# A change to a kernel

A Trainium2 kernel in Tile for eight cores. Each change is traced through the code before it is run; then its result is given, and at the end why.

## The inputs

From the reference program:

~~~python
kernel_name = 'mk_macaron_d2_jaxref_r8_b801ec'
~~~

The reference program's inputs, by name, type and shape, before any split over the cores:

~~~text
L0_attn_x: bfloat16 [1, 1024, 256]
L0_attn_Wq: bfloat16 [256, 256]
L0_attn_Wk: bfloat16 [64, 256]
L0_attn_Wv: bfloat16 [64, 256]
L0_attn_Wo: bfloat16 [256, 256]
L0_ffn_w_gate: bfloat16 [256, 8]
L0_ffn_w1: bfloat16 [8, 256, 512]
L0_ffn_w3: bfloat16 [8, 256, 512]
L0_ffn_w2: bfloat16 [8, 512, 256]
L1_attn_in_proj_w: bfloat16 [10272, 256]
L1_attn_conv_w: bfloat16 [6144, 1, 4]
L1_attn_conv_b: bfloat16 [6144]
L1_attn_dt_bias: bfloat16 [32]
L1_attn_A_log: bfloat16 [32]
L1_attn_D: bfloat16 [32]
L1_attn_norm_w: bfloat16 [4096]
L1_attn_out_proj_w: bfloat16 [256, 4096]
L1_ffn_w_gate: bfloat16 [256, 1024]
L1_ffn_w_up: bfloat16 [256, 1024]
L1_ffn_w_down: bfloat16 [1024, 256]
~~~

## The kernel

This version passes the check below. Parts that the changes do not touch are left out, as marked.

~~~python
import numpy as np
import ml_dtypes
import concourse.bass as bass
from concourse import mybir
F32 = mybir.dt.float32
BF = mybir.dt.bfloat16
I32 = mybir.dt.int32
AF = mybir.ActivationFunctionType
OP = mybir.AluOpType
AX = mybir.AxisListType
ET = mybir.EngineType
GROUPS = [list(range(8))]
def input_shard_spec():
    return {}
def _tables():
    half = 4
    inv = 1.0 / (10000.0 ** (np.arange(half, dtype=np.float32) / np.float32(half)))
    ang = np.arange(1024, dtype=np.float32)[:, None] * inv[None, :].astype(np.float32)
    c, s = np.cos(ang), np.sin(ang)
    cs = np.concatenate([c, c, -s, s], axis=1).astype(np.float32)
    cs = np.concatenate([cs, cs * np.float32(8.0 ** -0.5)], axis=1)
    cs = cs.reshape(2, 8, 64, 32).transpose(1, 0, 2, 3).reshape(8, 128, 32)
# ... lines 23 to 27 left out
        slots = [2 * ((r + q) % 4) + b for q in range(4) for b in range(2)]
# ... lines 29 to 34 left out
def kernel(tc, ins, outs):
    nc = tc.nc
    V, S, PE, GP, SY = nc.vector, nc.scalar, nc.tensor, nc.gpsimd, nc.sync
# ... lines 38 to 45 left out
    cp = es.enter_context(tc.tile_pool(name="const", bufs=1))
    wp = es.enter_context(tc.tile_pool(name="work", bufs=2))
    def T(shape, dt, name):
        return cp.tile(list(shape), dt, name=name)
    ms, eps = ExitStack(), ExitStack()
    mop = ms.enter_context(tc.tile_pool(name="moew", bufs=1))
    ep = eps.enter_context(tc.tile_pool(name="ep", bufs=1))
    xall = ep.tile([128, 4, 256], BF, name="xall")
# ... lines 54 to 62 left out
    w1 = [mop.tile([128, 2, 512], BF, name=f"w1_{e}") for e in range(8)]
    w3 = [mop.tile([128, 2, 512], BF, name=f"w3_{e}") for e in range(8)]
    w2 = [mop.tile([128, 4, 256], BF, name=f"w2_{e}") for e in range(8)]
# ... lines 66 to 68 left out
    def load_slot(ws, wv, e):
        SY.dma_start(out=ws[e][:], in_=wv[bass.ds((pid + e // 2) % 4, 1), e % 2].rearrange("a p k i -> (a p) k i"))
# ... lines 71 to 84 left out
    wq_n = mop.tile([128, 2, 256], BF, name="wq_n")
    SY.dma_start(out=wq_n[:], in_=ins["L0_attn_Wq"].rearrange("(o p) e -> p o e", p=128))
    wkv_n = mop.tile([128, 256], BF, name="wkv_n")
    SY.dma_start(out=wkv_n[0:64, :], in_=ins["L0_attn_Wk"][:, :])
    SY.dma_start(out=wkv_n[64:128, :], in_=ins["L0_attn_Wv"][:, :])
    wo_n = mop.tile([128, 2, 256], BF, name="wo_n")
# ... lines 91 to 106 left out
    def hold(tile, till):
        GP.tensor_copy(out=tile, in_=till)
    def load_mid(till):
        for ws, wv in ((w1, w1v), (w3, w3v), (w2, w2v)):
            for e in (6, 7):
                hold(ws[e][0:1, 0, 0:1], till)
        for e in (6, 7):
            load_slot(w1, w1v, e)
            load_slot(w3, w3v, e)
            load_slot(w2, w2v, e)
# ... lines 117 to 148 left out
    wgx = ep.tile([128, 2, 8, 8], F32, name="wgx")
# ... lines 150 to 155 left out
    GP.memset(nhalf[:], -0.5)
    junk = T([128, 512], BF, "junk")
    GP.memset(junk[:], 0.0)
    def warm(n, psp, name, pin=True, **kw):
        w = psp.tile([128, 512], F32, name=name, **kw)
        for _ in range(n):
            i = PE.matmul(w[:], lhsT=junk[:, 0:128], rhs=junk[:], start=True, stop=True)
            if pin:
                tc.keep_in_program_order(i)
    def layernorm(x, tag):
        st = wp.tile([128, 6], F32, name=f"st_{tag}", tag="st")
        mv = wp.tile([128, 2], F32, name=f"mv_{tag}", tag="mv")
        ve = wp.tile([128, 1], F32, name=f"ve_{tag}", tag="ve")
        r = wp.tile([128, 1], F32, name=f"rs_{tag}", tag="rstd")
        V.bn_stats(out=st[:], in_=x)
        V.bn_aggr(out=mv[:], in_=st[:])
        V.tensor_scalar(out=ve[:], in0=mv[:, 1:2], scalar1=1e-5, scalar2=None, op0=OP.add)
        GP.tensor_tensor(out=r[:], in0=ve[:], in1=nhalf[:], op=OP.pow)
        xn = wp.tile([128, 256], F32, name=f"xn_{tag}", tag="xn")
        V.tensor_scalar(out=xn[:], in0=x, scalar1=mv[:, 0:1], scalar2=r[:], op0=OP.subtract, op1=OP.mult)
        return xn
    def ln_T(x, psp, tag, want_f32=False, want_lo=False, fill=0, ftag="o"):
        if fill:
            warm(fill, psp, f"warm_{tag}", tag=ftag)
        xn = layernorm(x, tag)
        tp = psp.tile([128, 2, 128], F32, name=f"lnT_{tag}", tag="misc")
        for k in range(2):
            PE.transpose(tp[:, k, :], xn[:, k * 128:(k + 1) * 128], identf[:])
        xT = wp.tile([128, 2, 128], BF, name=f"xT_{tag}", tag="xT")
        V.tensor_copy(out=xT[:], in_=tp[:])
        if want_lo:
            xTl = wp.tile([128, 2, 128], BF, name=f"xTl_{tag}", tag="xTl")
# ... lines 188 to 191 left out
        xTf = wp.tile([128, 2, 128], F32, name=f"xTf_{tag}", tag="xTf")
        S.copy(out=xTf[:], in_=tp[:])
        return xT, xTf
    wqkvT = mop.tile([128, 2, 384], BF, name="wqkvT")
    woT = mop.tile([128, 2, 256], BF, name="woT")
    def prep_att(psw):
        for k in range(2):
            t = psw.tile([128, 3, 128], BF, name=f"wqk{k}", tag="misc")
            for o in range(2):
                PE.transpose(t[:, o, :], wq_n[:, o, k * 128:(k + 1) * 128], identb[:])
            PE.transpose(t[:, 2, :], wkv_n[:, k * 128:(k + 1) * 128], identb[:])
            V.tensor_copy(out=wqkvT[:, k, :], in_=t[:].rearrange("p a b -> p (a b)"))
        t = psw.tile([128, 2, 2, 128], BF, name="wot", tag="misc")
        for k in range(2):
            for o in range(2):
                PE.transpose(t[:, k, o, :], wo_n[:, o, k * 128:(k + 1) * 128], identb[:])
        V.tensor_copy(out=woT[:], in_=t[:].rearrange("p k a b -> p k (a b)"))
    def moe(x_in, tag, extra=None):
        x_out = T([128, 256], F32, f"xmoe_{tag}")
        with tc.psum_pool(name=f"ps_moe{tag}", bufs=2, reuse_waits="tile") as psp:
            xT, xTf = ln_T(x_in, psp, f"moe{tag}", True, fill=6)
            lg = psp.tile([128, 8], F32, name=f"lg{tag}", tag="misc")
            for k in range(2):
                PE.matmul(lg[:], lhsT=xTf[:, k, :], rhs=wgf[:, k, :], start=k == 0, stop=k == 1)
            th = wp.tile([128, 8], F32, name=f"th{tag}", tag="r8a")
            S.activation(out=th[:], in_=lg[:], func=AF.Tanh, scale=1.0 / 30.0)
            nm = wp.tile([128, 1], F32, name=f"nm{tag}", tag="r1a")
            V.tensor_reduce(out=nm[:], in_=th[:], axis=AX.X, op=OP.max)
            V.tensor_scalar(out=nm[:], in0=nm[:], scalar1=-15.0, scalar2=None, op0=OP.mult)
            ex = wp.tile([128, 8], F32, name=f"ex{tag}", tag="r8b")
            sm = wp.tile([128, 1], F32, name=f"sm{tag}", tag="r1b")
            tt = wp.tile([128, 8], F32, name=f"tt{tag}", tag="r8e")
            S.activation(out=tt[:], in_=th[:], func=AF.Tanh, scale=15.0, bias=nm[:])
            dn = wp.tile([128, 8], F32, name=f"dn{tag}", tag="r8f")
# ... lines 226 to 229 left out
            gt = wp.tile([128, 8, 8], F32, name=f"gt{tag}", tag="r64a")
            eq = wp.tile([128, 8, 8], F32, name=f"eq{tag}", tag="r64b")
# ... lines 232 to 237 left out
            rk = wp.tile([128, 8], F32, name=f"rk{tag}", tag="r8c")
            V.tensor_reduce(out=rk[:], in_=gt[:], axis=AX.X, op=OP.add)
            ri = wp.tile([128, 1], F32, name=f"ri{tag}", tag="r1c")
            V.reciprocal(out=ri[:], in_=sm[:])
            V.tensor_scalar(out=rk[:], in0=rk[:], scalar1=1.5, scalar2=0.5, op0=OP.is_lt, op1=OP.mult)
            wt = wp.tile([128, 8], F32, name=f"wt{tag}", tag="r8d")
            V.scalar_tensor_tensor(out=wt[:], in0=ex[:], scalar=ri[:], in1=rk[:], op0=OP.mult, op1=OP.mult)
            for e in range(8):
                h1 = psp.tile([128, 4, 128], F32, name=f"h1_{tag}{e}", tag="h1")
                h3 = psp.tile([128, 4, 128], F32, name=f"h3_{tag}{e}", tag="h3")
# ... lines 248 to 252 left out
                sg = wp.tile([128, 4, 128], F32, name=f"sg{tag}{e}", tag="sg")
                S.activation(out=sg[:], in_=h1[:], func=AF.Silu)
                hT = wp.tile([128, 4, 128], BF, name=f"hT{tag}{e}", tag="hT")
# ... lines 256 to 258 left out
                o = psp.tile([128, 256], F32, name=f"o{tag}{e}", tag="o")
                for m in range(4):
                    PE.matmul(o[:], lhsT=hT[:, m, :], rhs=w2[e][:, m, :], start=m == 0, stop=m == 3)
                V.scalar_tensor_tensor(out=x_out[:], in0=o[:], scalar=wt[:, e:e + 1],
                                       in1=x_in if e == 0 else x_out[:], op0=OP.mult, op1=OP.add)
        return x_out
# ... lines 265 to 290 left out
    def prep_mamba():
        def win(m0):
            def go(psw):
                t = psw.tile([128, 2, 2, 128], BF, name=f"wint{m0}", tag="misc")
                for k in range(2):
                    for m in range(2):
                        PE.transpose(t[:, k, m, :], win_n[:, m0 + m, k * 128:(k + 1) * 128], identb[:])
                S.copy(out=winT[:, :, m0:m0 + 2, :], in_=t[:])
            return go
        def wdt(psw):
            t = psw.tile([128, 2, 4], BF, name="wdtt", tag="misc")
            for k in range(2):
                PE.transpose(t[:, k, :], wdt_n[:, k * 128:(k + 1) * 128], identb[0:4, 0:4])
            S.copy(out=wdtT[:], in_=t[:])
        def wout(i):
            def go(psw):
                t = psw.tile([128, 2, 128], BF, name=f"wout{i}", tag="misc")
                for o in range(2):
                    PE.transpose(t[:, o, :], wou_n[:, o, i, :], identb[:])
                S.activation(out=woutT[:, i, :], in_=t[:].rearrange("p a b -> p (a b)"), func=AF.Copy,
                             scale=nwf[:, i:i + 1])
            return go
# ... lines 313 to 320 left out
    def ffn(x_in, tag, dt=F32, extra=()):
        extra = list(extra)
        def more(n):
            for _ in range(min(n, len(extra))):
                extra.pop(0)(psp)
        x_out = T([128, 256], dt, f"xffn_{tag}")
        with tc.psum_pool(name=f"ps_ffn{tag}", bufs=2, reuse_waits="tile") as psp:
            xT, _ = ln_T(x_in, psp, f"ffn{tag}", fill=7)
            with tc.manual_schedule(engines={ET.PE, ET.DVE}):
                o = psp.tile([128, 256], F32, name=f"fo{tag}", tag="o")
                hl, Wl, al = [], [], []
                for b in range(2):
                    g = psp.tile([128, 4, 128], F32, name=f"fg{tag}{b}", tag="h1")
                    u = psp.tile([128, 4, 128], F32, name=f"fu{tag}{b}", tag="h3")
# ... lines 335 to 339 left out
                    sg = wp.tile([128, 4, 128], F32, name=f"fsg{tag}{b}", tag="sg")
                    S.activation(out=sg[:], in_=g[:], func=AF.Silu)
                    h = wp.tile([128, 4, 128], F32, name=f"fh{tag}{b}", tag="fh")
                    V.tensor_tensor(out=h[:], in0=sg[:], in1=u[:], op=OP.mult)
                    a = wp.tile([128, 4, 128], F32, name=f"fa{tag}{b}", tag="fa")
                    S.activation(out=a[:], in_=h[:], func=AF.Abs)
                    hl.append(h)
                    al.append(a)
                warm(3 if extra else 5, psp, f"warm2_{tag}", pin=False, tag="o")
                more(2)
                hs_l = []
                for b in range(2):
                    W = psp.tile([128, 4, 128], F32, name=f"fW{tag}{b}", tag="h1")
                    PE.matmul(W[:], lhsT=onesb[0:1, :], rhs=crow[:], start=True, stop=False, skip_group_check=True)
                    Wl.append(W)
                for b in range(2):
                    a, W = al[b], Wl[b]
                    gA = wp.tile([128, 3, 128], BF, name=f"fgA{tag}{b}", tag="fgA")
                    gB = wp.tile([128, 2, 128], BF, name=f"fgB{tag}{b}", tag="fgB")
                    gC = wp.tile([128, 128], BF, name=f"fgC{tag}{b}", tag="fgC")
# ... lines 360 to 369 left out
                for b in range(2):
                    hs = wp.tile([128, 4, 128], BF, name=f"fhs{tag}{b}", tag="fhs")
# ... lines 372 to 384 left out
    def moe_split():
        xn = ep.tile([128, 4, 256], F32, name="xn_e")
        xT = ep.tile([128, 2, 4, 128], BF, name="xT_e")
        xTl = ep.tile([128, 2, 4, 128], BF, name="xTl_e")
        with tc.psum_pool(name="ps_ep", bufs=2, reuse_waits="tile") as psp:
            warm(9, psp, "warm_e", pin=False, tag="o")
            tc.keep_in_program_order(S.preload_act_table_set("sqrt_and_others"))
            rs = []
            for g in range(2):
                st = ep.tile([128, 2, 6], F32, name=f"st_e{g}")
                mv = ep.tile([128, 2, 2], F32, name=f"mv_e{g}")
                r = ep.tile([128, 2], F32, name=f"rs_e{g}")
# ... lines 397 to 402 left out
            for g in range(2):
                mv, r = rs[g]
                V.reciprocal(out=r[:], in_=r[:])
                tp = psp.tile([128, 2, 2, 128], F32, name=f"tp_e{g}", tag="misc")
# ... lines 407 to 414 left out
            lg = psp.tile([128, 4, 8], F32, name="lg_e", tag="misc")
            th = ep.tile([128, 4, 8], F32, name="th_e")
            sgs = []
            def h1(e, m):
                h = psp.tile([128, 4, 128], F32, name=f"h1e{e}{m}", tag="h1")
                for g in range(2):
                    for k in range(2):
                        PE.matmul(h[:, 2 * g:2 * g + 2, :], lhsT=w1[e][:, k, m * 128:(m + 1) * 128],
                                  rhs=xT[:, k, 2 * g:2 * g + 2, :], start=k == 0, stop=k == 1)
                sg = ep.tile([128, 4, 128], BF, name=f"sge{e}{m}")
                S.activation(out=sg[:], in_=h[:], func=AF.Silu)
                sgs.append(sg)
# ... lines 427 to 435 left out
            nm = ep.tile([128, 4], F32, name="nm_e")
            V.tensor_reduce(out=nm[:], in_=th[:], axis=AX.X, op=OP.max)
            dz = ep.tile([128, 4, 8], F32, name="dz_e")
            V.tensor_tensor(out=dz[:], in0=th[:], in1=nm[:].unsqueeze(2).to_broadcast([128, 4, 8]), op=OP.subtract)
            tt = ep.tile([128, 4, 8], F32, name="tt_e")
            S.activation(out=tt[:], in_=dz[:], func=AF.Tanh, scale=15.0)
            gt = ep.tile([128, 4, 2, 8], F32, name="gt_e")
            eq = ep.tile([128, 4, 2, 8], F32, name="eq_e")
# ... lines 444 to 450 left out
            rk = ep.tile([128, 4, 2], F32, name="rk_e")
            V.tensor_reduce(out=rk[:], in_=gt[:], axis=AX.X, op=OP.add)
            V.tensor_scalar(out=rk[:], in0=rk[:], scalar1=1.5, scalar2=0.5, op0=OP.is_lt, op1=OP.mult)
            dn = ep.tile([128, 4, 8], F32, name="dn_e")
# ... lines 455 to 457 left out
            sm = ep.tile([128, 4], F32, name="sm_e")
# ... lines 459 to 461 left out
            wt = ep.tile([128, 4, 2], BF, name="wt_e")
            V.tensor_tensor(out=wt[:], in0=rk[:], in1=sm[:].unsqueeze(2).to_broadcast([128, 4, 2]), op=OP.mult)
            h1(0, 3)
            h1(1, 0)
# ... lines 466 to 468 left out
            for e in range(2):
                wb = psp.tile([128, 4, 128], F32, name=f"wb_e{e}", tag="misc")
                for i in range(4):
                    PE.matmul(wb[:, i, :], lhsT=wt[:, i, e:e + 1].to_broadcast([128, 128]), rhs=identb[:],
                              start=True, stop=True)
                wbs.append(ep.tile([128, 4, 128], BF, name=f"wbs_e{e}"))
                S.copy(out=wbs[e][:], in_=wb[:])
            h1(1, 3)
            sgw = [ep.tile([128, 4, 128], BF, name=f"sgw_e{m}") for m in range(4)]
# ... lines 478 to 480 left out
            xw1 = ep.tile([128, 2, 4, 128], BF, name="xw_e")
            xw = [xT, xw1]
            ot = [psp.tile([128, 512], F32, name=f"ot{eh}", tag="o") for eh in range(2)]
            hTs = {}
            def h3(n):
                e, m = divmod(n, 4)
                h = psp.tile([128, 4, 128], F32, name=f"h3e{n}", tag="h3")
                for k in range(2):
                    PE.matmul(h[:], lhsT=w3[e][:, k, m * 128:(m + 1) * 128], rhs=xw[e][:, k], start=k == 0, stop=k == 1)
                hT = hTs[n] = wp.tile([128, 4, 128], BF, name=f"hTe{n}", tag="hT")
                V.tensor_tensor(out=hT[:], in0=sgs[n][:], in1=h[:], op=OP.mult)
            def o(n):
                e, m = divmod(n, 4)
                for eh in range(2):
                    PE.matmul(ot[eh][:], lhsT=w2[e][:, m, eh * 128:(eh + 1) * 128],
                              rhs=hTs[n][:].rearrange("p a f -> p (a f)"), start=n == 0, stop=n == 7)
            h3(0)
            h3(1)
            V.tensor_tensor(out=xw1[:], in0=xT[:], in1=wbs[1][:].unsqueeze(1).to_broadcast([128, 2, 4, 128]), op=OP.mult)
            for n in range(8):
                o(n)
                if n < 6:
                    h3(n + 2)
            po = ep.tile([128, 8, 2, 64], BF, name="po_e")
            pr = ep.tile([128, 8, 2, 64], BF, name="pr_e")
            for eh in range(2):
                (S.copy if eh == 0 else V.tensor_copy)(out=po[:, :, eh, :],
                                                       in_=ot[eh][:].rearrange("p (s j) -> p s j", s=8))
            with tc.collective(replica_groups=GROUPS, shared_outs=[pr[:]], sems=1, stream="moe") as cc:
                (recv,) = cc.sems
                inc = cc.remote_dma_broadcast_einops(
                    pr[:].rearrange("p r k j -> p r (k j)"), po[:].rearrange("p s k j -> p s (k j)"),
                    remote_sem=recv, rearrange="R p S f -> S p R f")
                cc.wait_inc(recv, inc, acquire=[pr[:]])
            prep_att(psp)
            warm(3, psp, "warm_f", tag="h1")
            xo = psp.tile([128, 256], F32, name="xo_e", tag="h3")
            for hf in range(2):
                ps = slice(hf * 64, hf * 64 + 64)
                for k in range(2):
                    for R in range(4):
                        PE.matmul(xo[ps, k * 128:(k + 1) * 128], lhsT=pr[:, 4 * hf + R, k, :], rhs=identb[:],
                                  start=R == 0, stop=R == 3, tile_position=(0, hf * 64))
            V.tensor_tensor(out=x1[:], in0=xo[:], in1=xs[:], op=OP.add)
            order.__exit__(None, None, None)
            load_mid(pr[0:1, 0, 0, 0:1])
    moe_split()
    eps.close()
    x2 = T([128, 256], F32, "x2")
    k0m = mop.tile([128, 128], BF, name="k0m")
    kvm = mop.tile([128, 256], BF, name="kvm")
    k0a = mop.tile([128, 8, 128], BF, name="k0a")
    vka = mop.tile([128, 8, 256], BF, name="vka")
    keys = (k0a[:], vka[:, :, 128:256])
    kp = mop.tile([128, 8, 32], BF, name="kp")
    qp = mop.tile([128, 2, 4, 4, 32], BF, name="qp")
    GP.memset(kp[:], 0.0)
    GP.memset(kp[:, :, 24:25], -1.0)
    n40 = T([128, 1], F32, "n40")
    GP.memset(n40[:], -40.0)
    GP.memset(qp[:], 0.0)
    GP.memset(kvm[:, 0:128], 1.0)
    zerob = T([128, 128], BF, "zerob")
    GP.memset(zerob[:], 0.0)
    ones32 = T([128, 128], F32, "ones32")
    GP.memset(ones32[:], 1.0)
    qT = mop.tile([128, 2, 4, 128], BF, name="qT")
    gate_t = T([1, 1], BF, "gate_t")
    with tc.psum_pool(name="ps_qkv", bufs=1, reuse_waits="tile") as psp:
        tc.keep_in_program_order(S.preload_act_table_set("sqrt_and_others"))
        xT, xTl = ln_T(x1[:], psp, "att", want_lo=True, fill=7, ftag="warm")
        order = tc.manual_schedule(engines={ET.PE, ET.Activation, ET.DVE})
        order.__enter__()
        kv = psp.tile([128, 128], F32, name="kv")
        ktp = [psp.tile([128, 128], BF, name=f"ktp{s}", **({} if s else {"tag": "misc"})) for s in (1, 0)][::-1]
        qq = psp.tile([128, 256], F32, name="qq")
        for t, c in ((kv, slice(256, 384)), (qq, slice(0, 256))):
            for i, xx in enumerate((xT, xTl)):
                for k in range(2):
                    PE.matmul(t[:], lhsT=xx[:, k, :], rhs=wqkvT[:, k, c], start=i + k == 0, stop=i + k == 2)
        wb = psp.tile([128, 512], F32, name="warm_q", tag="warm")
        def fill(n):
            for _ in range(n):
                PE.matmul(wb[:], lhsT=junk[:, 0:128], rhs=junk[:], start=True, stop=True)
        rr = mop.tile([128, 40, 8], F32, name="rr")
        r2 = mop.tile([128, 40, 8], F32, name="r2")
        sq = mop.tile([128, 40, 8], F32, name="sq")
        nrm = T([128, 40], F32, "nrm")
        cq = T([128, 32], F32, "cq")
        kd = kv[:].rearrange("p (h d) -> p h d", d=8)
        qd = qq[:].rearrange("p (h d) -> p h d", d=8)
        def rope(src, lo, o, *between):
            n = src.shape[1]
            hi = lo + n
            V.tensor_tensor(out=rr[:, lo:hi, :], in0=src,
                            in1=cst[:, o:o + 8].unsqueeze(1).to_broadcast([128, n, 8]), op=OP.mult)
            V.tensor_tensor(out=r2[:, lo:hi, 0:4], in0=src[:, :, 4:8],
                            in1=cst[:, o + 8:o + 12].unsqueeze(1).to_broadcast([128, n, 4]), op=OP.mult)
            for f in between[:1]:
                f()
            V.tensor_tensor(out=r2[:, lo:hi, 4:8], in0=src[:, :, 0:4],
                            in1=cst[:, o + 12:o + 16].unsqueeze(1).to_broadcast([128, n, 4]), op=OP.mult)
            for f in between[1:]:
                f()
            V.tensor_tensor(out=rr[:, lo:hi, :], in0=rr[:, lo:hi, :], in1=r2[:, lo:hi, :], op=OP.add)
        def gather(dst, src, stream):
            with tc.collective(replica_groups=GROUPS, shared_outs=[dst[:]], sems=1, stream=stream) as cc:
                (recv,) = cc.sems
                inc = cc.remote_dma_broadcast_einops(dst[:], src, remote_sem=recv, repeat="R p f -> S p R f")
                cc.wait_inc(recv, inc, acquire=[dst[:]])
        def q_T(psp, s, **kw):
            qtp = psp.tile([128, 4, 128], BF, name=f"qtp{s}", **kw)
            for g in range(4):
                PE.transpose(qtp[:, g, :], qp[:, s, g].rearrange("p j d -> p (j d)"), identb[:])
            V.tensor_copy(out=qT[:, s], in_=qtp[:])
        def q_parts(s):
            V.tensor_copy(out=qp[:, s, :, :, 0:8], in_=qr[s])
            GP.tensor_copy(out=qp[:, s, :, :, 16:24], in_=qr[s])
            V.tensor_tensor(out=qp[:, s, :, :, 8:16], in0=qr[s], in1=qp[:, s, :, :, 0:8], op=OP.subtract)
        qr = [rr[:, s * 16:s * 16 + 16, :].rearrange("p (j g) d -> p g j d", g=4) for s in range(2)]
        S.activation(out=sq[:, 32:40, :], in_=kd[:, 0:8], func=AF.Square)
        rope(kd[:, 0:8], 32, 0)
        kr = rr[:, 32:40, :]
        V.tensor_copy(out=kp[:, :, 0:8], in_=kr)
        S.activation(out=sq[:, 0:32, :], in_=qd, func=AF.Square)
        S.copy(out=kp[:, :, 8:16], in_=kr)
        V.tensor_tensor(out=kp[:, :, 16:24], in0=kr, in1=kp[:, :, 0:8], op=OP.subtract)
        fill(3)
        for s in range(2):
            PE.transpose(ktp[s][:], kp[:, s * 4:(s + 1) * 4, :].rearrange("p j d -> p (j d)"), identb[:])
        V.tensor_reduce(out=nrm[:, 32:40], in_=sq[:, 32:40, :], axis=AX.X, op=OP.add)
        kms = psp.tile([128, 8], F32, name="kms")
        PE.matmul(kms[:], lhsT=ones32[:], rhs=nrm[:, 32:40], start=True, stop=True)
        S.copy(out=kvm[:, 0:128].rearrange("p (h d) -> p h d", d=16)[:, :, 0:8], in_=kd[:, 8:16])
        for d in (4, 2):
            GP.tensor_tensor(out=sq[:, 0:32, 0:d], in0=sq[:, 0:32, 0:d], in1=sq[:, 0:32, d:2 * d], op=OP.add)
        GP.tensor_tensor(out=nrm[:, 0:32], in0=sq[:, 0:32, 0], in1=sq[:, 0:32, 1], op=OP.add)
        def keys_out():
            V.tensor_copy(out=k0m[:], in_=ktp[0][:])
            gather(k0a, k0m[:], "k0")
        def shifts():
            V.tensor_tensor(out=cq[:].rearrange("p (h g) -> p h g", g=4),
                            in0=nrm[:, 0:32].rearrange("p (h g) -> p h g", g=4),
                            in1=kms[:].unsqueeze(2).to_broadcast([128, 8, 4]), op=OP.mult)
            S.activation(out=cq[:], in_=cq[:], func=AF.Sqrt, scale=2.56 / 1024.0)
            S.activation(out=qp[:, :, :, :, 24], in_=cq[:].rearrange("p (s j g) -> p s g j", s=2, g=4), func=AF.Relu,
                         bias=n40[:])
            S.preload_act_table_set("exp_and_others")
        rope(qd[:, 0:16], 0, 16, keys_out, shifts)
        q_parts(0)
        V.tensor_copy(out=kvm[:, 128:256], in_=ktp[1][:])
        gather(vka, kvm[:], "vk")
        fill(4)
        q_T(psp, 0)
        fill(1)
        rope(qd[:, 16:32], 16, 16)
        q_parts(1)
        order.__exit__(None, None, None)
        gate = GP.tensor_copy(out=gate_t[:], in_=qp[0:1, 1, 0, 0, 16:17])
        with tc.issue_after(gate.ins):
            load_late(vka[0:1, 0, 0:1])
    ctok = mop.tile([128, 256], BF, name="ctok")
    cT = mop.tile([128, 2, 128], BF, name="cT")
    def attend(psp, pp, tag, check=None):
        pairs = [(s, R, jj) for s in range(2) for R in range(8) for jj in range(2)]
        oc, exs = {}, {}
        def emit_sc(n):
            s, R, jj = pairs[n]
            sc = psp.tile([128, 2, 512], F32, name=f"sc{tag}{n}", tag="sc", bufs=3)
            for j2 in range(2):
                j = jj * 2 + j2
                PE.matmul(sc[:, j2, :], lhsT=keys[s][32 * j:32 * j + 32, R, :],
                          rhs=qT[32 * j:32 * j + 32, s].rearrange("p g q -> p (g q)"), start=True, stop=True)
            exs[n] = pp.tile([128, 2, 512], BF, name=f"ex{tag}{n}", tag="ex")
            S.activation(out=exs[n][:], in_=sc[:], func=AF.Exp)
        def emit_pv(n):
            s, R, jj = pairs[n]
            if R == 0 and jj == 0:
                oc[s] = psp.tile([128, 512], F32, name=f"oc{tag}{s}", tag="oc", bufs=2)
                PE.matmul(oc[s][:], lhsT=zerob[:], rhs=qT[:, s].rearrange("p g q -> p (g q)"), start=True,
                          stop=False, skip_group_check=True)
            for j2 in range(2):
                j = jj * 2 + j2
                kv = s * 4 + j
                PE.matmul(oc[s][32 * j:32 * j + 16, :], lhsT=vka[:, R, kv * 16:kv * 16 + 16],
                          rhs=exs[n][:, j2, :], start=False, stop=R == 7, tile_position=(0, 32 * j),
                          skip_group_check=True)
        tz = {}
        def norm_a(s):
            ov = oc[s][:].rearrange("p (g q) -> p g q", g=4)
            ocs = []
            for n in range(2):
                ocs.append(wp.tile([128, 2, 128], F32, name=f"ocs{tag}{s}{n}", tag=f"ocs{n}"))
                V.tensor_copy(out=ocs[n][:], in_=ov[:, 2 * n:2 * n + 2])
            tz[s] = psp.tile([128, 4, 4, 32], F32, name=f"tz{tag}{s}", tag="oc", bufs=2)
            return ocs
        def norm_t(s, ocs, g):
            PE.transpose(tz[s][:, g].rearrange("p j d -> p (j d)"), ocs[g // 2][:, g % 2, :], identf[:])
        def norm_b(s):
            rz = wp.tile([128, 4, 4], F32, name=f"rz{tag}{s}", tag="rz")
            V.reciprocal(out=rz[:], in_=tz[s][:, :, :, 8])
            V.tensor_tensor(out=ctok[:, s * 128:(s + 1) * 128].rearrange("p (j g d) -> p g j d", j=4, g=4),
                            in0=tz[s][:, :, :, 0:8], in1=rz[:].unsqueeze(3).to_broadcast([128, 4, 4, 8]), op=OP.mult)
            if check is not None:
                zg = wp.tile([128, 4, 4], F32, name=f"zg{tag}{s}", tag="zg")
                V.tensor_scalar(out=zg[:], in0=tz[s][:, :, :, 8], scalar1=1e-30, scalar2=None, op0=OP.is_ge)
                V.scalar_tensor_tensor(out=check[:, s].rearrange("p (a b) -> p a b", a=4), in0=tz[s][:, :, :, 8],
                                       scalar=1e36, in1=zg[:], op0=OP.is_le, op1=OP.mult)
        emit_sc(0)
        emit_sc(1)
        q_T(psp, 1, tag="oc", bufs=2)
        for u in range(1, 16):
            emit_sc(2 * u)
            emit_sc(2 * u + 1)
            emit_pv(2 * u - 2)
            emit_pv(2 * u - 1)
            if u == 8:
                ocs0 = norm_a(0)
            if 10 <= u < 14:
                norm_t(0, ocs0, u - 10)
            if u == 14:
                norm_b(0)
        emit_pv(30)
        emit_pv(31)
        warm(2, psp, f"warm_t{tag}", tag="sc", bufs=3)
        ocs1 = norm_a(1)
        for g in range(4):
            norm_t(1, ocs1, g)
        warm(2, psp, f"warm_u{tag}", tag="sc", bufs=3)
        norm_b(1)
        wo_out(psp, tag, check)
    def wo_out(psp, tag, check=None):
        ct = psp.tile([128, 2, 128], BF, name=f"ct{tag}", tag="sc", bufs=3)
        ao = psp.tile([128, 256], F32, name=f"ao{tag}", tag="sc", bufs=3)
        if check is not None:
            cnt = psp.tile([1, 32], F32, name=f"cnt{tag}", tag="sc", bufs=3)
        for s in range(2):
            PE.transpose(ct[:, s, :], ctok[:, s * 128:(s + 1) * 128], identb[:])
        if check is not None:
            PE.matmul(cnt[:], lhsT=onesb[:, 0:1], rhs=check[:].rearrange("p s f -> p (s f)"), start=True, stop=True)
            V.tensor_copy(out=cT[:], in_=ct[:])
            V.tensor_reduce(out=flag[:], in_=cnt[:], axis=AX.X, op=OP.min)
        else:
            V.tensor_copy(out=cT[:], in_=ct[:])
        for s in range(2):
            PE.matmul(ao[:], lhsT=cT[:, s, :], rhs=woT[:, s, :], start=s == 0, stop=s == 1)
        V.tensor_tensor(out=x2[:], in0=ao[:], in1=x1[:], op=OP.add)
    warm_a = T([128, 1], F32, "warm_a")
    goodz = T([128, 2, 16], BF, "goodz")
    flag = T([1, 1], I32, "flag")
    with tc.psum_pool(name="ps_att", bufs=1, reuse_waits="tile") as psp, \
            tc.tile_pool(name="pexp", bufs=6) as pp, \
            tc.manual_schedule(engines={ET.PE, ET.Activation}):
        attend(psp, pp, "", goodz)
        with tc.issue_after(gate.ins):
            prep_mamba_pool()
        S.activation(out=nA[:], in_=hvf[:, 1, :], func=AF.Exp)
    good = nc.values_load(flag[0:1, 0:1], min_val=0, max_val=128)
    with tc.If(good < 128):
        rmax = T([128, 4, 4], F32, "rmax")
        with tc.tile_pool(name="redo", bufs=1) as rp, tc.For_i(0, 2, 1) as s:
            kall = rp.tile([128, 2, 8, 128], BF, name="kall")
            for n in range(2):
                V.tensor_copy(out=kall[:, n], in_=keys[n])
            qTm = rp.tile([128, 4, 128], BF, name="qTm")
            qT0 = rp.tile([128, 4, 128], BF, name="qT0")
            ks = rp.tile([128, 8, 128], BF, name="ks")
            vs = rp.tile([128, 8, 64], BF, name="vs")
            V.tensor_copy(out=qT0[:], in_=qT[:, bass.ds(s, 1)].rearrange("p a g q -> p (a g) q"))
            V.tensor_copy(out=ks[:], in_=kall[:, bass.ds(s, 1)].rearrange("p a r f -> p (a r) f"))
            V.tensor_copy(out=vs[:], in_=vka[:, :, bass.ds(s * 64, 64)])
            with tc.psum_pool(name="ps_max", bufs=1) as psp:
                for g in range(4):
                    for j in range(4):
                        rows = slice(32 * j, 32 * j + 32)
                        mx = psp.tile([128, 2, 512], F32, name=f"mx{g}{j}", tag="mx", bufs=2)
                        for R0 in range(2):
                            PE.matmul(mx[:, R0, :], lhsT=qT0[rows, g, :],
                                      rhs=ks[rows, R0 * 4:R0 * 4 + 4, :], start=True, stop=True)
                        V.tensor_reduce(out=rmax[:, g, j:j + 1], in_=mx[:].rearrange("p a b -> p (a b)"),
                                        axis=AX.X, op=OP.max)
                qs = wp.tile([128, 4, 4, 32], BF, name="qs")
                V.tensor_copy(out=qs[:], in_=qp[:, bass.ds(s, 1)].rearrange("p a g j d -> p (a g) j d"))
                V.tensor_tensor(out=qs[:, :, :, 24], in0=qs[:, :, :, 24], in1=rmax[:], op=OP.add)
                qtp = psp.tile([128, 4, 128], BF, name="qtm", tag="qtm", bufs=1)
                for g in range(4):
                    PE.transpose(qtp[:, g, :], qs[:, g].rearrange("p j d -> p (j d)"), identb[:])
                V.tensor_copy(out=qTm[:], in_=qtp[:])
            with tc.psum_pool(name="ps_att2", bufs=1) as psp, tc.tile_pool(name="pexp2", bufs=4) as pp:
                oc = psp.tile([128, 512], F32, name="ocm", tag="oc", bufs=2)
                PE.matmul(oc[:], lhsT=zerob[:], rhs=qTm[:].rearrange("p g q -> p (g q)"), start=True,
                          stop=False, skip_group_check=True)
                for R in range(8):
                    for jj in range(2):
                        sc = psp.tile([128, 2, 512], F32, name=f"scm{R}{jj}", tag="sc", bufs=2)
                        for j2 in range(2):
                            j = jj * 2 + j2
                            PE.matmul(sc[:, j2, :], lhsT=ks[32 * j:32 * j + 32, R, :],
                                      rhs=qTm[32 * j:32 * j + 32].rearrange("p g q -> p (g q)"), start=True, stop=True)
                        ex = pp.tile([128, 2, 512], BF, name=f"exm{R}{jj}", tag="ex")
                        S.activation(out=ex[:], in_=sc[:], func=AF.Exp)
                        for j2 in range(2):
                            j = jj * 2 + j2
                            PE.matmul(oc[32 * j:32 * j + 16, :], lhsT=vs[:, R, j * 16:j * 16 + 16],
                                      rhs=ex[:, j2, :], start=False, stop=R == 7, tile_position=(0, 32 * j),
                                      skip_group_check=True)
                ocs = rp.tile([128, 4, 128], F32, name="ocsm")
                V.tensor_copy(out=ocs[:], in_=oc[:].rearrange("p (g q) -> p g q", g=4))
                tz = psp.tile([128, 4, 4, 32], F32, name="tzm", tag="oc", bufs=2)
                for g in range(4):
                    PE.transpose(tz[:, g].rearrange("p j d -> p (j d)"), ocs[:, g, :], identf[:])
                rz = wp.tile([128, 4, 4], F32, name="rzm", tag="rz")
                V.reciprocal(out=rz[:], in_=tz[:, :, :, 8])
                V.tensor_tensor(out=ctok[:, bass.ds(s * 128, 128)].rearrange("p (j g d) -> p g j d", j=4, g=4),
                                in0=tz[:, :, :, 0:8], in1=rz[:].unsqueeze(3).to_broadcast([128, 4, 4, 8]), op=OP.mult)
        with tc.psum_pool(name="ps_att3", bufs=1) as psp:
            wo_out(psp, "m")
    tc.keep_in_program_order(S.preload_act_table_set("silu_and_others"))
    tc.keep_in_program_order(S.activation(out=warm_a[:], in_=zerob[:, 0:1], func=AF.Silu))
    V.tensor_scalar(out=nA[:], in0=nA[:], scalar1=-1.0, scalar2=None, op0=OP.mult)
    x3 = moe(x2[:], "b")
    ms.close()
    mam = es.enter_context(tc.tile_pool(name="mam", bufs=1, reuse_waits="tile"))
    x4 = ffn(x3[:], "a", extra=prep_mamba())
    x5 = T([128, 256], F32, "x5")
    xTa = mam.tile([128, 8, 2, 2, 64], BF, name="xTa")
    pre = mam.tile([128, 6, 1027], BF, name="pre")
    xc = mam.tile([128, 6, 1024], BF, name="xc")
    gt = mam.tile([128, 4, 1024], BF, name="gt")
    GP.memset(pre[:, :, 0:3], 0.0)
    with tc.psum_pool(name="ps_ln5", bufs=1, reuse_waits="tile") as psp:
        xT, _ = ln_T(x4[:], psp, "mam", fill=6, ftag="warm")
        with tc.collective(replica_groups=GROUPS, shared_outs=[xTa[:]], sems=1, stream="xt") as cc:
            (recv,) = cc.sems
            inc = cc.remote_dma_broadcast_einops(
                xTa[:].rearrange("p R k h j -> p R (k h j)"), xT[:].rearrange("p k f -> p (k f)"),
                remote_sem=recv, repeat="R p f -> S p R f")
            cc.wait_inc(recv, inc, acquire=[xTa[:]])
    dtf = T([128, 8, 4], F32, "dtf")
    af = T([128, 8, 4], F32, "af")
    ab = T([128, 8, 4], BF, "ab")
    dec = T([128, 8, 4], F32, "dec")
    etot = T([128, 8, 4], F32, "etot")
    epst = T([128, 1], F32, "epst")
    GP.memset(epst[:], 1e-6)
    state = [T([128, 4, 128], BF, f"state{i}") for i in range(2)]
    ta = mam.tile([128, 8, 4, 128], BF, name="ta")
    yb = ta
    Eall = mam.tile([128, 8, 2, 4, 128], BF, name="Eall")
    etI = mam.tile([128, 7, 4, 128], BF, name="etI")
    with tc.psum_pool(name="ps_mam", bufs=1, reuse_waits="tile") as psp, \
            tc.tile_pool(name="m2", bufs=3) as mp:
        def bank(name, tag, shape=(128, 4, 128), dt=F32, bufs=2):
            return psp.tile(list(shape), dt, name=name, tag=tag, bufs=bufs)
        def fill(n):
            warm = bank(f"warm{n}", "D", (128, 512))
            for _ in range(n):
                tc.keep_in_program_order(PE.matmul(warm[:], lhsT=identb[:], start=True, stop=True,
                                                   rhs=dg[:, 0].rearrange("p k f -> p (k f)")))
        fill(10)
        order = tc.manual_schedule(engines={ET.Activation})
        order.__enter__()
        tc.keep_in_program_order(S.preload_act_table_set("natural_log_exp_and_others"))
        dps = bank("dps", "X", (128, 8, 4), bufs=1)
        for c in range(8):
            hf, c4 = divmod(c, 4)
            for b in range(2):
                for k in range(2):
                    PE.matmul(dps[64 * b:64 * b + 64, c, :], lhsT=xTa[:, 2 * c4 + b, k, hf, :], rhs=wdtT[:, k, :],
                              start=k == 0, stop=k == 1, tile_position=(0, 64 * b))
        V.tensor_tensor(out=dtf[:], in0=dps[:], in1=hvf[:, 0, :].unsqueeze(1).to_broadcast([128, 8, 4]), op=OP.add)
        tx = T([128, 8, 4], F32, "tx")
        dtr = dtf[:].rearrange("p c h -> p (c h)")
        V.scalar_tensor_tensor(out=tx[:].rearrange("p c h -> p (c h)"), in0=dtr,
                               scalar=-1.0, in1=dtr, op0=OP.mult, op1=OP.min)
        S.activation(out=tx[:], in_=tx[:], func=AF.Exp)
        S.activation(out=tx[:], in_=tx[:], func=AF.Ln, bias=1.0)
        V.scalar_tensor_tensor(out=dtr, in0=dtr, scalar=0.0, in1=tx[:].rearrange("p c h -> p (c h)"),
                               op0=OP.max, op1=OP.add)
        V.tensor_tensor(out=af[:], in0=dtf[:], in1=nA[:].unsqueeze(1).to_broadcast([128, 8, 4]), op=OP.mult)
        V.tensor_copy(out=ab[:], in_=af[:])
        cum = bank("cum", "B", (128, 2, 32), bufs=1)
        PE.matmul(cum[:, 0, :], lhsT=tri[:], rhs=af[:].rearrange("p c h -> p (c h)"), start=True, stop=True)
        PE.matmul(cum[:, 1, :], lhsT=ones32[:], rhs=af[:].rearrange("p c h -> p (c h)"), start=True, stop=True)
        cums = T([128, 2, 32], F32, "cums")
        V.tensor_copy(out=cums[:], in_=cum[:])
        V.tensor_tensor(out=cums[:, 0, :], in0=cums[:, 1, :], in1=cums[:, 0, :], op=OP.subtract)
        for c in range(8):
            for h in range(4):
                eng = V if c in (0, 1, 4) else GP
                eng.tensor_scalar(out=ta[:, c, h, :], in0=tris[:], scalar1=af[:, c, h:h + 1], scalar2=1.0,
                                  op0=OP.mult, op1=OP.mult)
        def decay_vectors():
            S.activation(out=dec[:].rearrange("p c h -> p (c h)"), in_=cums[:, 0, :], func=AF.Exp)
            S.activation(out=etot[:].rearrange("p c h -> p (c h)"), in_=cums[:, 1, :], func=AF.Exp)
            V.tensor_tensor(out=dec[:], in0=dec[:], in1=dtf[:], op=OP.mult)
        def decays(c):
            for n in range(2):
                dd = bank(f"dd{c}_{n}", "D")
                for h in range(4):
                    PE.matmul(dd[:, h, :], lhsT=ta[:, c, h, :] if n == 0 else
                              ab[:, c, h:h + 1].to_broadcast([128, 128]), rhs=trib[:], start=True, stop=True)
                S.activation(out=Eall[:, c, n], in_=dd[:], func=AF.Exp)
        def proj(hf, m):
            pj = bank(f"pj{hf}{m}", "P", (128, 512))
            for k in range(2):
                PE.matmul(pj[:], lhsT=winT[:, k, m, :], rhs=xTa[:, :, k, hf, :], start=k == 0, stop=k == 1)
            if m < 4:
                S.activation(out=gt[:, m, hf * 512:(hf + 1) * 512], in_=pj[:], func=AF.Silu)
            else:
                V.tensor_copy(out=pre[:, m - 4, 3 + hf * 512:3 + (hf + 1) * 512], in_=pj[:])
        def conv(hf, m):
            mm = m - 4
            if hf == 0 and m >= 6 and m < 8:
                cs = mp.tile([128, 512], F32, name=f"cs{hf}{m}", tag="cs", bufs=2)
                V.tensor_scalar(out=cs[:], in0=pre[:, mm, hf * 512:hf * 512 + 512], scalar1=cwf[:, mm, 0:1],
                                scalar2=cbf[:, mm:mm + 1], op0=OP.mult, op1=OP.add)
                for k in range(1, 4):
                    V.scalar_tensor_tensor(out=cs[:], in0=pre[:, mm, hf * 512 + k:hf * 512 + k + 512],
                                           scalar=cwf[:, mm, k:k + 1], in1=cs[:], op0=OP.mult, op1=OP.add)
                S.activation(out=xc[:, mm, hf * 512:(hf + 1) * 512], in_=cs[:], func=AF.Silu)
                return
            spare = {(0, 4): "X", (0, 5): "B"}.get((hf, m))
            cv = bank(f"cv{hf}{m}", spare or "C", (128, 512), bufs=1 if spare else 2)
            for k in range(4):
# ... lines 906 to 910 left out
        def state_rows(c):
            ts = slice(c * 128, (c + 1) * 128)
            cpr = cprs[c] = mp.tile([128, 4, 128], BF, name=f"cpr{c}", tag="cpr", bufs=7)
            GP.tensor_tensor(out=cpr[:], in0=Eall[:, c, 1],
                             in1=xc[:, 5, ts].unsqueeze(1).to_broadcast([128, 4, 128]), op=OP.mult)
        def chunk_a(c):
# ... lines 917 to 922 left out
            xtok = xtoks[c] = mp.tile([128, 5, 128], BF, name=f"xtok{c}", tag="xtok")
            (V.tensor_copy if c < 4 else S.copy)(out=xtok[:], in_=xtp[:])
            cbm = mp.tile([128, 128], BF, name=f"cbm{c}", tag="cbm")
# ... lines 926 to 928 left out
            M = Ms[c] = mp.tile([128, 4, 128], BF, name=f"M{c}", tag="M")
            V.tensor_tensor(out=M[:], in0=Eall[:, c, 0], in1=cbm[:].unsqueeze(1).to_broadcast([128, 4, 128]),
                            op=OP.mult)
            if c < 7:
                xst = xsts[c] = mp.tile([128, 4, 128], BF, name=f"xst{c}", tag="xst")
                GP.tensor_tensor(out=xst[:], in0=xtok[:, 0:4, :],
                                 in1=dec[:, c, :].unsqueeze(2).to_broadcast([128, 4, 128]), op=OP.mult)
            xdt = xdts[c] = mp.tile([128, 4, 128], BF, name=f"xdt{c}", tag="xdt")
# ... lines 937 to 939 left out
        def chunk_b(c):
            chunk_r(c)
            chunk_y(c)
            chunk_g(c)
            chunk_s(c)
        def chunk_r(c):
            if c < 7:
                stp = bank(f"stp{c}", "D")
                PE.matmul(stp[:].rearrange("p h d -> p (h d)"), lhsT=xtoks[c][:, 4, :],
                          rhs=xsts[c][:].rearrange("p h d -> p (h d)"), start=True, stop=c == 0,
                          skip_group_check=True)
                if c > 0:
                    for h in range(4):
                        PE.matmul(stp[:, h, :], lhsT=etI[:, c, h, :], rhs=state[c % 2][:, h, :], start=False,
                                  stop=True, skip_group_check=True)
                S.copy(out=state[(c + 1) % 2][:], in_=stp[:])
        def chunk_y(c):
            ts = slice(c * 128, (c + 1) * 128)
            Y = bank(f"Y{c}", "D")
            for h in range(4):
                PE.matmul(Y[:, h, :], lhsT=xdts[c][:, h, :], rhs=Ms[c][:, h, :], start=True, stop=False)
                PE.matmul(Y[:, h, :], lhsT=dD[:, h, :], rhs=xc[:, h, ts], start=False, stop=c == 0)
                if c > 0:
                    PE.matmul(Y[:, h, :], lhsT=state[c % 2][:, h, :], rhs=cprs[c][:, h, :], start=False, stop=True)
            Ys[c] = Y
        def chunk_g(c):
            ts = slice(c * 128, (c + 1) * 128)
            V.tensor_tensor(out=yb[:, c], in0=Ys[c][:], in1=gt[:, :, ts], op=OP.mult)
        ysqs = {}
        def chunk_s(c):
            chunk_sa(c)
            chunk_sb(c)
        def chunk_sa(c):
            ysq = ysqs[c] = mp.tile([128, 4, 128], BF, name=f"ysq{c}", tag="ysq")
            if c < 3:
                V.tensor_tensor(out=ysq[:], in0=yb[:, c], in1=yb[:, c], op=OP.mult)
            else:
                S.activation(out=ysq[:], in_=yb[:, c], func=AF.Square)
        def chunk_sb(c):
            hf, c4 = divmod(c, 4)
            ysq = ysqs[c]
            ssp = bank(f"ssp{c}", "B", (128, 4), bufs=1)
            for h in range(4):
                PE.matmul(ssp[:, h:h + 1], lhsT=ysq[:, h, :], rhs=onesb[:, 0:1], start=True, stop=True)
            V.tensor_copy(out=ss[hf][:, c4 * 4:c4 * 4 + 4], in_=ssp[:])
        ssa = [T([128, 8, 16], F32, f"ssa{hf}") for hf in range(2)]
        def sums(hf):
            with tc.collective(replica_groups=GROUPS, shared_outs=[ssa[hf][:]], sems=1, stream=f"ss{hf}") as cc:
                (recv,) = cc.sems
                inc = cc.remote_dma_broadcast_einops(ssa[hf][:], ss[hf][:], remote_sem=recv, repeat="R p f -> S p R f")
                cc.wait_inc(recv, inc, acquire=[ssa[hf][:]])
        rsb = {}
        def rstd(hf):
            sm = T([128, 16, 8], F32, f"ssm{hf}")
            V.tensor_tensor(out=sm[:], in0=ssa[hf][:].rearrange("p r f -> p f r"),
                            in1=hmt.unsqueeze(1).to_broadcast([128, 16, 8]), op=OP.mult)
            vr = T([128, 16], F32, f"vr{hf}")
            V.tensor_reduce(out=vr[:], in_=sm[:], axis=AX.X, op=OP.add)
            S.activation(out=vr[:], in_=vr[:], func=AF.Sqrt, bias=epst[:])
            return vr
        def rstd_b(hf, vr):
            rsf = T([128, 16], F32, f"rsf{hf}")
            V.reciprocal(out=rsf[:], in_=vr[:])
            rsb[hf] = T([128, 16], BF, f"rsb{hf}")
            V.tensor_copy(out=rsb[hf][:], in_=rsf[:])
        ops, pos = {}, {}
        def outp(hf, c4):
# ... lines 1007 to 1012 left out
            if c4 >= 2 if hf == 0 else c4 == 1:
                rps = mp.tile([128, 4, 128], BF, name=f"rps{c}", tag="rps")
# ... lines 1015 to 1018 left out
        def outm(hf, c4):
            c = hf * 4 + c4
            if c4 == 0:
                ops[hf] = [bank(f"op{hf}{eh}", "C" if hf == 0 else "XB"[eh], (128, 512), bufs=2 - hf) for eh in range(2)]
            for eh in range(2):
                for h in range(4):
                    PE.matmul(ops[hf][eh][:, c4 * 128:(c4 + 1) * 128], lhsT=woutT[:, h, eh * 128:(eh + 1) * 128],
                              rhs=yb[:, c, h, :], start=h == 0, stop=h == 3)
        def exchange(hf):
            po = mp.tile([128, 8, 2, 64], BF, name=f"po{hf}", tag="po")
            pr = mp.tile([128, 8, 2, 64], BF, name=f"pr{hf}", tag="pr")
# ... lines 1030 to 1039 left out
        def resid(hf):
            pr = pos[hf]
            xo = bank(f"xo{hf}", "P", (128, 256))
            ps = slice(hf * 64, hf * 64 + 64)
            for k in range(2):
                for R in range(8):
                    PE.matmul(xo[ps, k * 128:(k + 1) * 128], lhsT=pr[:, R, k, :], rhs=identb[:],
                              start=R == 0, stop=R == 7, tile_position=(0, hf * 64))
            V.tensor_tensor(out=x5[ps, :], in0=xo[ps, :], in1=x4[ps, :], op=OP.add)
        def carry(c, eng):
            for h in range(4):
                eng.tensor_scalar(out=etI[:, c, h, :], in0=identb[:], scalar1=etot[:, c, h:h + 1], scalar2=1.0,
                                  op0=OP.mult, op1=OP.mult)
# ... lines 1053 to 1153 left out
~~~

## The check

Each version is built for the chip and then run in the instruction-level simulator with its race detector on. The run must end, and the outputs must be finite and agree with the reference within bounds. A version can fail by a data race, a semaphore race, a deadlock, NaN or inf, wrong values, a read of memory that it has not written, or a refusal by the build. The simulator fills memory that was never written with NaN and refuses most reads of bytes that still belong to an earlier tile. Tile gives a tile its slot at its first write; tiles of one tag take their slots in the order in which the code first writes them, while other ready work may be reordered; a deadlock over slots is found when the kernel is built. The race detector takes semaphore waits and drains, with what follows from them, as order. Queue order serves between TensorE's matmuls and transposes, except in the row-tile case below; on another engine it does not order a compute instruction's write after an earlier compute instruction's read, whatever the distance. It also counts as data races, when nothing orders them, two engines on one PSUM bank and 32-partition quadrant, reads included; two matmuls from different row tiles of one tiling mode into one bank and quadrant; and two Pool instructions in which different Q7 cores both read or both write the same 16 partitions, the cores being counted from each operand's start partition. A wait on an engine's compute instruction covers its earlier compute instructions. Most reads of SBUF or PSUM bytes last written under another tensor's name are refused, padding included.

## Change 1, to the kernel above

~~~diff
--- before.py
+++ after.py
@@ -694,6 +694,8 @@
             emit_sc(2 * u + 1)
             emit_pv(2 * u - 2)
             emit_pv(2 * u - 1)
+            if u >= 13:
+                warm(2, psp, f"warm_v{tag}{u}", tag="oc", bufs=2)
             if u == 8:
                 ocs0 = norm_a(0)
             if 10 <= u < 14:
@@ -702,7 +704,7 @@
                 norm_b(0)
         emit_pv(30)
         emit_pv(31)
-        warm(2, psp, f"warm_t{tag}", tag="sc", bufs=3)
+        warm(3, psp, f"warm_t{tag}", tag="sc", bufs=3)
         ocs1 = norm_a(1)
         for g in range(4):
             norm_t(1, ocs1, g)
~~~

### Trace

1. The diff, hunk by hunk.
   - Hunk 1, in `attend`, inside `for u in range(1, 16)`: for `u >= 13`, so u = 13, 14, 15, it adds `warm(2, psp, f"warm_v{tag}{u}", tag="oc", bufs=2)`. This touches PSUM tag "oc" of pool `ps_att`, with two TensorE matmuls per call, placed after `emit_pv(2 * u - 1)` and before the `norm_a`/`norm_t`/`norm_b` tests.
   - Hunk 2: `warm_t` goes from 2 to 3 matmuls, on tag "sc", bufs=3. No new tile.

2. Shapes and operands of the new tile. `warm` makes `psp.tile([128, 512], F32)`, which is 2048 bytes per partition, one bank. Tag "sc" has 3 slots of [128, 2, 512] F32, or 6 banks, and tag "oc" has 2 slots of one bank. The total is 8 banks of 8, and the new tile is no larger than the existing "oc" maximum, so the pool does not grow. `junk` is BF, set by `GP.memset(junk[:], 0.0)`, with lhsT [128, 128] and rhs [128, 512]. The matmul is legal and nothing unwritten is read.

3. Hunk 2: does a third matmul into `warm_t` disturb anything? It writes the same tile with `start=True, stop=True`, which nobody reads. It takes a slot exactly as two matmuls did. Only time is added, and this closes.

4. The "oc" tiles in order of first write, before the new lines.
   - `q_T(psp, 1, tag="oc", bufs=2)` writes `qtp1`: slot A. Its reader is `V.tensor_copy(out=qT[:, s], ...)`, after which A can be freed.
   - u = 1: `emit_pv(0)` has s=0, R=0, jj=0, so `oc[0]` is first written: slot B.
   - u = 8: `emit_pv(14)` and `emit_pv(15)` finish s=0. `norm_a(0)` copies `oc[0]` into `ocs`, releasing B. It calls `tile()` for `tz[0]`, but that is not yet a first write.
   - u = 9: `emit_pv(16)` has s=1, R=0, jj=0, so `oc[1]` is first written: slot A.
   - u = 10: `norm_t(0, ocs0, 0)` first writes `tz[0]`: slot B.

5. How long do these last two live? `oc[1]` is accumulated up to `emit_pv(31)` after the loop and read by `norm_a(1)` after that. `tz[0]` gets g = 0, 1, 2, 3 at u = 10, 11, 12, 13 and is read by `norm_b(0)` at u = 14, through `V.reciprocal` and the `ctok` multiply, plus the two `check` operations. Both slots are therefore held from u = 10 until `norm_b(0)`.

6. Trip u = 13 by hand. TensorE order is `emit_sc(26)`, `emit_sc(27)`, `emit_pv(24)`, `emit_pv(25)`, then the new `warm_v13`, then `norm_t(0, ocs0, 3)`. Which slot can `warm_v13` take at its first write? A is held by `oc[1]`: its further writes `emit_pv(26)` to `emit_pv(31)` all lie behind `warm_v13`. B is held by `tz[0]`: its last write, transpose g=3, lies directly behind `warm_v13`, and its readers come after that transpose, as `V.reciprocal` reads all of `tz[s][:, :, :, 8]`.

7. Could the scheduler move `norm_t(0, ocs0, 3)` ahead of the warm matmuls? The block runs under `tc.manual_schedule(engines={ET.PE, ET.Activation})`, and `warm` with the default `pin=True` also calls `tc.keep_in_program_order(i)`. TensorE is thus kept in the written order, so the transpose cannot pass. VectorE is outside the manual set, but moving `norm_b(0)` does not help, because it needs the g=3 data.

8. Does the choice between slots matter? With A, the wait is for `norm_a(1)`, which needs `emit_pv(31)` behind `warm_v13`. With B, the wait is for `norm_b(0)`, which needs transpose g=3 behind `warm_v13`. Either way the wait closes a cycle.

9. The remaining trips, taken alone. At u = 14, `warm_v14` precedes `norm_b(0)`, but the g=3 transpose would already be issued, so VectorE could release B. At u = 15, B would be free after `warm_v14`. Neither is a fault by itself. After the loop, `tz[1]` would take B and proceed. Only u = 13 blocks.

10. Weighing. The cycle at u = 13 holds on every schedule permitted by the fixed TensorE order: `warm_v13` waits for a slot whose release needs a later TensorE instruction. It arises in slot assignment, while the kernel is built, before any value or race can appear. Nothing else in the diff raises a fault. The forecast is a deadlock over the "oc" slots.

Verdict before the run: it deadlocks (chance of passing: 3 in 100).

### Result

The version deadlocked.

~~~text
concourse.bass_interp.DeadlockException: Deadlock detected!
Tile warm_v13_900 (needed by I-901, InstMatmult from kernel.py::162) is waiting for a slot of tag 'oc' of pool 'ps_att' (bufs=2); all of that tag's slots are held by oc1_835, tz0_824.
If the tiles on a line above must be live at the same time, raise bufs= for their tag or give some of them another tag.
Core 0, ins I-902, InstMatmult from kernel.py::162 deadlocked waiting for instruction I-901, InstMatmult from kernel.py::162 to start in instruction I-902
Core 0, ins I-903, InstMatmult from kernel.py::678 deadlocked waiting for instruction I-902, InstMatmult from kernel.py::162 to start in instruction I-903
Core 0, ins I-905, InstMatmult from kernel.py::652 deadlocked waiting for instruction I-903, InstMatmult from kernel.py::678 to start in instruction I-905
Core 0, ins I-906, InstMatmult from kernel.py::652 deadlocked waiting for instruction I-905, InstMatmult from kernel.py::652 to start in instruction I-906
Core 0, ins I-908, InstActivation from kernel.py::655 deadlocked waiting for instruction I-906, InstMatmult from kernel.py::652 to complete in instruction I-908
Core 0, ins I-908, InstActivation from kernel.py::655 deadlocked waiting for instruction I-905, InstMatmult from kernel.py::652 to complete in instruction I-908
Core 0, ins I-910, InstMatmult from kernel.py::652 deadlocked waiting for instruction I-906, InstMatmult from kernel.py::652 to start in instruction I-910
Core 0, ins I-911, InstMatmult from kernel.py::652 deadlocked waiting for instruction I-905, InstMatmult from concourse/kernel
~~~

## Trying a fix

Steps 6 to 8 found it: `warm_v13_900`, needed by I-901, waits while `oc1_835` and `tz0_824` hold both 'oc' slots; the message is cut. A repair must put `norm_t` g=3 and `norm_b(0)` before that first write; reordering both needs no ninth bank.

~~~diff
--- before.py
+++ after.py
@@ -695,12 +695,12 @@
             emit_pv(2 * u - 2)
             emit_pv(2 * u - 1)
-            if u >= 13:
-                warm(2, psp, f"warm_v{tag}{u}", tag="oc", bufs=2)
             if u == 8:
                 ocs0 = norm_a(0)
             if 10 <= u < 14:
                 norm_t(0, ocs0, u - 10)
-            if u == 14:
+            if u == 13:
                 norm_b(0)
+            if u >= 13:
+                warm(2, psp, f"warm_v{tag}{u}", tag="oc", bufs=2)
         emit_pv(30)
         emit_pv(31)
~~~

At u = 13 the last transpose and `norm_b(0)` now precede `warm_v13`, so `tz0` can be released by VectorE without any later TensorE instruction. The three warm tiles and then `tz1` use that slot in turn, while `oc1` keeps the other; eight banks remain enough. The new risk is bank reuse after VectorE reads and between TensorE writes: the former has the slot wait, the latter queue order with full row tiles. A pass is likely. Chance of passing: 91 in 100.

The patched version passed the check.

The run confirms that the deadlock is gone; the patched version was not run on a chip. The patch cures the fault for the check and keeps all three `warm_v` calls. It gives up the overlap of `norm_b(0)` with trip 14's scores, since the warm matmuls ahead of `emit_sc(28)` wait for it. "A repair must put" is too strong: a slot of another tag would also break this wait.

## Why change 1 failed

The deciding rule is that a tile takes its slot at its first write, and waits while every slot of its tag is live; the check's text gives the first part and the message shows the second. Before the change, no TensorE instruction that asked for an "oc" slot stood between `norm_t(0, ocs0, 0)` and `norm_b(0)`, so two slots were enough for `oc[1]` and `tz[0]`.

On a chip. The build stops while the instructions are being ordered, so no program exists and nothing reaches a chip.

The trace in hindsight. Steps 4 to 8 decided it, and they hold: they gave both holders and the transpose stuck behind the warm matmul. Step 9's view that a warm before `norm_b(0)` in trip 14 would be harmless alone was not run: the patched version moves `norm_b(0)` into trip 13, ahead of every `warm_v` call. The steps that decided it rested on no left-out lines. Step 3's third `warm_t` matmul stays in the patched version, which passed, though not tested alone.

To carry over. When a tile is added to a tag in code whose engine order is fixed, list the live holders of every slot at its first write and, if none is free, check that at least one can be released without any instruction, on any engine, that must come after that write.
